# Attention front end: placement of the V projection in PSUM bank `psA`, its semaphore gates, and the order of the ScalarE evacuations

A Trainium2 kernel in raw Bass, reviewed for correctness before it was run.

## The reference

~~~python
import numpy as np
import jax
import jax.numpy as jnp
def _softmax(x, axis=-1):
    return jax.nn.softmax(x, axis=axis)
def _gelu(x):
    return jax.nn.gelu(x, approximate=True)
def _silu(x):
    return jax.nn.silu(x)
def _sigmoid(x):
    return jax.nn.sigmoid(x)
def _layernorm(x, axis=-1, eps=1e-05):
    m = jnp.mean(x, axis=axis, keepdims=True)
    v = jnp.var(x, axis=axis, keepdims=True)
    return (x - m) / jnp.sqrt(v + eps)
def _scatter_add(tgt, idx, src, axis=0):
    return tgt.at[idx].add(src)
def _segment_sum(src, seg, n):
    return jax.ops.segment_sum(src, seg, n)
kernel_name = 'mk_vit_tower_d1_tok_img1024_r4_3bfeac'
def setup_inputs(seed: int=0):
    np.random.seed(seed)
    _w = jnp.asarray
    def _rec_inputs():
        import jax
        import jax.numpy as jnp
        _rk = jax.random.key(seed)
        x = -7.10856e-05 + 0.999911 * jax.random.normal(jax.random.fold_in(_rk, 1), (16, 4, 128, 256), jnp.float32)
        return x
    x = _rec_inputs()
    def _L0_tok_setup():
        import jax, jax.numpy as jnp
        import numpy as np
        NUM_GROUPS = 4
        IN_CHANNELS = 128
        HIDDEN = IN_CHANNELS // 4
        key = jax.random.key(seed)
        ks = jax.random.split(key, 5)
        B, G, C, D = (32, NUM_GROUPS, IN_CHANNELS, 256)
        x = jax.random.normal(ks[0], (B, G, C, D), dtype=jnp.float32)
        w1 = jax.random.normal(ks[1], (HIDDEN, C), dtype=jnp.float32) / np.sqrt(C)
        b1 = jnp.zeros((HIDDEN,), dtype=jnp.float32)
        w2 = jax.random.normal(ks[2], (C * G, HIDDEN), dtype=jnp.float32) / np.sqrt(HIDDEN)
        b2 = jnp.zeros((C * G,), dtype=jnp.float32)
        return {'x': x, 'w1': w1, 'b1': b1, 'w2': w2, 'b2': b2}
    _L0_tok_all = _L0_tok_setup()
    _L0_tok_in = {k: v for k, v in _L0_tok_all.items() if k in ('w1', 'b1', 'w2', 'b2')}
    del _L0_tok_all
    def _L0_attn_setup():
        import jax, jax.numpy as jnp
        import numpy as np
        from math import sqrt
        NUM_HEADS = 16
        key = jax.random.key(seed)
        ks = jax.random.split(key, 5)
        B, S, H = (2, 512, 256)
        scale = 0.02
        return {'x': jax.random.normal(ks[0], (B, S, H), dtype=jnp.float32), 'W_qkv': jax.random.normal(ks[1], (3 * H, H), dtype=jnp.float32) * scale, 'b_qkv': jax.random.normal(ks[2], (3 * H,), dtype=jnp.float32) * scale, 'W_o': jax.random.normal(ks[3], (H, H), dtype=jnp.float32) * scale, 'b_o': jax.random.normal(ks[4], (H,), dtype=jnp.float32) * scale}
    _L0_attn_all = _L0_attn_setup()
    _L0_attn_in = {k: v for k, v in _L0_attn_all.items() if k in ('W_qkv', 'b_qkv', 'W_o', 'b_o')}
    del _L0_attn_all
    def _L0_ffn_setup():
        import jax, jax.numpy as jnp
        import numpy as np
        from jax import lax
        HIDDEN = 256
        INTER = 128
        E = 64
        K = 6
        G = 8
        TG = 4
        NSH = 2
        ISH = INTER * NSH
        def _moe_forward(hidden_states, gate_w, gate_bias, eg_w, eu_w, ed_w, sg_w, su_w, sd_w):
            B, S, H = hidden_states.shape
            x = hidden_states.reshape(-1, H)
            T = x.shape[0]
            shared = jax.nn.silu(x @ sg_w.T) * (x @ su_w.T) @ sd_w.T
            logits = x @ gate_w.T
            scores = jax.nn.sigmoid(logits) + gate_bias
            group_scores = scores.reshape(T, G, E // G).max(axis=-1)
            _, sel_groups = lax.top_k(group_scores, TG)
            group_mask = jnp.zeros((T, G), scores.dtype).at[jnp.arange(T)[:, None], sel_groups].set(1.0)
            mask = jnp.repeat(group_mask, E // G, axis=1)
            masked_scores = scores * mask
            topk_w, topk_i = lax.top_k(masked_scores, K)
            topk_w = topk_w / (topk_w.sum(axis=-1, keepdims=True) + 1e-08)
            comb = jnp.zeros((T, E), x.dtype).at[jnp.arange(T)[:, None], topk_i].add(topk_w)
            h = jax.nn.silu(jnp.einsum('th,eih->eti', x, eg_w)) * jnp.einsum('th,eih->eti', x, eu_w)
            routed = jnp.einsum('eti,ehi,te->th', h, ed_w, comb)
            return (shared + routed).reshape(B, S, H)
        key = jax.random.key(seed)
        ks = jax.random.split(key, 9)
        s = 0.02
        return {'hidden_states': jax.random.normal(ks[0], (1, 256, HIDDEN), jnp.float32), 'gate_w': jax.random.normal(ks[1], (E, HIDDEN), jnp.float32) * s, 'gate_bias': jnp.zeros((E,), jnp.float32), 'eg_w': jax.random.normal(ks[2], (E, INTER, HIDDEN), jnp.float32) * s, 'eu_w': jax.random.normal(ks[3], (E, INTER, HIDDEN), jnp.float32) * s, 'ed_w': jax.random.normal(ks[4], (E, HIDDEN, INTER), jnp.float32) * s, 'sg_w': jax.random.normal(ks[5], (ISH, HIDDEN), jnp.float32) * s, 'su_w': jax.random.normal(ks[6], (ISH, HIDDEN), jnp.float32) * s, 'sd_w': jax.random.normal(ks[7], (HIDDEN, ISH), jnp.float32) * s}
    _L0_ffn_all = _L0_ffn_setup()
    _L0_ffn_in = {k: v for k, v in _L0_ffn_all.items() if k in ('gate_w', 'gate_bias', 'eg_w', 'eu_w', 'ed_w', 'sg_w', 'su_w', 'sd_w')}
    del _L0_ffn_all
    return {'x': x, 'L0_tok_w1': _L0_tok_in['w1'], 'L0_tok_b1': _L0_tok_in['b1'], 'L0_tok_w2': _L0_tok_in['w2'], 'L0_tok_b2': _L0_tok_in['b2'], 'L0_attn_W_qkv': _L0_attn_in['W_qkv'], 'L0_attn_b_qkv': _L0_attn_in['b_qkv'], 'L0_attn_W_o': _L0_attn_in['W_o'], 'L0_attn_b_o': _L0_attn_in['b_o'], 'L0_ffn_gate_w': _L0_ffn_in['gate_w'], 'L0_ffn_gate_bias': _L0_ffn_in['gate_bias'], 'L0_ffn_eg_w': _L0_ffn_in['eg_w'], 'L0_ffn_eu_w': _L0_ffn_in['eu_w'], 'L0_ffn_ed_w': _L0_ffn_in['ed_w'], 'L0_ffn_sg_w': _L0_ffn_in['sg_w'], 'L0_ffn_su_w': _L0_ffn_in['su_w'], 'L0_ffn_sd_w': _L0_ffn_in['sd_w']}
def reference(x, L0_tok_w1, L0_tok_b1, L0_tok_w2, L0_tok_b2, L0_attn_W_qkv, L0_attn_b_qkv, L0_attn_W_o, L0_attn_b_o, L0_ffn_gate_w, L0_ffn_gate_bias, L0_ffn_eg_w, L0_ffn_eu_w, L0_ffn_ed_w, L0_ffn_sg_w, L0_ffn_su_w, L0_ffn_sd_w):
    import jax
    import jax.numpy as jnp
    def _L0_tok_ref(x, w1, b1, w2, b2):
        import jax, jax.numpy as jnp
        import numpy as np
        NUM_GROUPS = 4
        IN_CHANNELS = 128
        HIDDEN = IN_CHANNELS // 4
        B, G, C, D = x.shape
        w = x.sum(axis=1).mean(axis=2)
        h = jax.nn.gelu(w @ w1.T + b1)
        w = h @ w2.T + b2
        w = w.reshape(B, C, G).transpose(2, 0, 1)
        w = jax.nn.softmax(w, axis=0)
        out = jnp.einsum('bgcd,gbc->bcd', x, w)
        return out
    def _L0_attn_ref(x, W_qkv, b_qkv, W_o, b_o):
        import jax, jax.numpy as jnp
        import numpy as np
        from math import sqrt
        NUM_HEADS = 16
        B, S, H = x.shape
        nh = NUM_HEADS
        hd = H // nh
        qkv = x @ W_qkv.T + b_qkv
        Q, K, V = (qkv[..., :H], qkv[..., H:2 * H], qkv[..., 2 * H:])
        Q = Q.reshape(B, S, nh, hd)
        K = K.reshape(B, S, nh, hd)
        V = V.reshape(B, S, nh, hd)
        scores = jnp.einsum('bqhd,bkhd->bhqk', Q, K)
        causal = jnp.tril(jnp.ones((S, S), dtype=bool))
        scores = jnp.where(causal, scores, -jnp.inf)
        probs = jax.nn.softmax(scores / sqrt(hd), axis=-1)
        out = jnp.einsum('bkhd,bhqk->bqhd', V, probs)
        out = out.reshape(B, S, H)
        return out @ W_o.T + b_o
    def _L0_ffn_ref(hidden_states, gate_w, gate_bias, eg_w, eu_w, ed_w, sg_w, su_w, sd_w):
        import jax, jax.numpy as jnp
        import numpy as np
        from jax import lax
        HIDDEN = 256
        INTER = 128
        E = 64
        K = 6
        G = 8
        TG = 4
        NSH = 2
        ISH = INTER * NSH
        def _moe_forward(hidden_states, gate_w, gate_bias, eg_w, eu_w, ed_w, sg_w, su_w, sd_w):
            B, S, H = hidden_states.shape
            x = hidden_states.reshape(-1, H)
            T = x.shape[0]
            shared = jax.nn.silu(x @ sg_w.T) * (x @ su_w.T) @ sd_w.T
            logits = x @ gate_w.T
            scores = jax.nn.sigmoid(logits) + gate_bias
            group_scores = scores.reshape(T, G, E // G).max(axis=-1)
            _, sel_groups = lax.top_k(group_scores, TG)
            group_mask = jnp.zeros((T, G), scores.dtype).at[jnp.arange(T)[:, None], sel_groups].set(1.0)
            mask = jnp.repeat(group_mask, E // G, axis=1)
            masked_scores = scores * mask
            topk_w, topk_i = lax.top_k(masked_scores, K)
            topk_w = topk_w / (topk_w.sum(axis=-1, keepdims=True) + 1e-08)
            comb = jnp.zeros((T, E), x.dtype).at[jnp.arange(T)[:, None], topk_i].add(topk_w)
            h = jax.nn.silu(jnp.einsum('th,eih->eti', x, eg_w)) * jnp.einsum('th,eih->eti', x, eu_w)
            routed = jnp.einsum('eti,ehi,te->th', h, ed_w, comb)
            return (shared + routed).reshape(B, S, H)
        return _moe_forward(hidden_states, gate_w, gate_bias, eg_w, eu_w, ed_w, sg_w, su_w, sd_w)
    h = _L0_tok_ref(x, L0_tok_w1, L0_tok_b1, L0_tok_w2, L0_tok_b2)
    h = h + _L0_attn_ref(_layernorm(h, axis=-1), L0_attn_W_qkv, L0_attn_b_qkv, L0_attn_W_o, L0_attn_b_o)
    h = h + _L0_ffn_ref(_layernorm(h, axis=-1), L0_ffn_gate_w, L0_ffn_gate_bias, L0_ffn_eg_w, L0_ffn_eu_w, L0_ffn_ed_w, L0_ffn_sg_w, L0_ffn_su_w, L0_ffn_sd_w)
    return h
_drawn_inputs = setup_inputs
def setup_inputs(seed=0):
    import zlib
    import numpy as np
    out = dict(_drawn_inputs(seed))
    spreads = {'L0_tok_b1': (0.0, 0.1), 'L0_tok_b2': (0.0, 0.1), 'L0_ffn_gate_bias': (0.0, 0.787)}
    factors = {'L0_attn_b_qkv': 3.736,
     'L0_ffn_gate_w': 6.736,
     'L0_ffn_eg_w': 5.882,
     'L0_ffn_eu_w': 5.801,
     'L0_ffn_ed_w': 5.799,
     'L0_ffn_sg_w': 4.535,
     'L0_ffn_su_w': 4.487,
     'L0_ffn_sd_w': 4.494}
    for name, (base, spread) in spreads.items():
        noise = np.random.default_rng([zlib.crc32(name.encode()), seed]).standard_normal(out[name].shape)
        drawn = base * np.exp(spread * noise) if base else spread * noise
        out[name] = jnp.asarray(drawn.astype(out[name].dtype))
    for name, factor in factors.items():
        out[name] = (out[name] * factor).astype(out[name].dtype)
    return out
~~~

## The kernel before

This version passed the check below.

Parts that the change does not touch are left out, as marked.

~~~python
import concourse.bass as bass
from concourse import mybir
from contextlib import ExitStack
F32 = mybir.dt.float32
BF16 = mybir.dt.bfloat16
I32 = mybir.dt.int32
ALU = mybir.AluOpType
ACT = mybir.ActivationFunctionType
AX = mybir.AxisListType.X
SP, PE, POOL = mybir.EngineType.SP, mybir.EngineType.PE, mybir.EngineType.Pool
SCALAR, VECTOR = mybir.EngineType.Activation, mybir.EngineType.DVE
P = 128
NB = 16
NG = 4
D = 256
KT = D // P
TOKENS = NB * P
HID = 32
HEADS, HD = 16, 16
GH = 4
NGRP = HEADS // GH
E, INTER, TOPK = 64, 128, 6
EG, TOPG = 8, 4
EPS = 1e-5
BIG = 3.0e38
NEG = -1.0e30
REGION = TOKENS + P
SLOTS = E * REGION
ROW = D + 2
W_AT, TO_AT = D, D + 1
NTILES = (TOKENS * TOPK - E) // P + E
U = 12
TURNS = -(-NTILES // U)
FULL = TOKENS * TOPK // P // U
NT = TURNS * U
NTAB = NT + 2
RING = 8
NY = 4
NFIN = 6
NROW = 4
TAIL_AHEAD = 2
DEAD = 20
NOWHERE = 1 << 30
WCOLS = KT * 2 * INTER + D
_at = 0
C_AT = {}
# ... lines 47 to 50 left out
C_COLS = _at
# ... lines 52 to 54 left out
def build(nc, x, w1t, b1, w2t, b2, wqkv, bqkv, wo, bo, gate, gbias, sgu, sd, wexp, const, out):
    ds = bass.ds
    slots_dram = nc.dram_tensor("slot_rows", (SLOTS + DEAD * P, ROW), F32, kind="Internal").ap()
    y_dram = nc.dram_tensor("y_rows", (TOKENS * TOPK + NY * P, D), F32, kind="Internal").ap()
    with ExitStack() as ctx:
        def sb(name, shape, dt=F32):
            return ctx.enter_context(nc.sbuf_tensor(name, shape, dt))
        def psum(name):
            return ctx.enter_context(nc.psum_tensor(name, [P, 512], F32))
        def sem(name):
            return ctx.enter_context(nc.semaphore(name))
# ... lines 66 to 78 left out
        b2_sb = sb("b2_sb", [P, NG])
        wqkv_sb = sb("wqkv_sb", [P, KT, 3 * D])
        bqkv_sb = sb("bqkv_sb", [P, 6])
        bv_wide = sb("bv_wide", [P, KT, P])
# ... lines 83 to 102 left out
        xn = sb("xn", [P, 2, D])
        xnt = sb("xnt", [P, 2, KT, P])
        qt = sb("qt", [P, 2, 2, P])
        kpair = sb("kpair", [P, 2, 2, 2, P])
        bq_small = sb("bq_small", [P, 2])
        bk_half = sb("bk_half", [P, 2, 2])
        vaug = sb("vaug", [P, 2, HEADS, 2 * HD])
        nmax = sb("nmax", [P, GH, GH])
        prob = sb("prob", [P, 2, GH, P])
        probt = sb("probt", [P, 2, GH, P])
        ot_sb = sb("ot_sb", [P, NGRP, P])
        rden = sb("rden", [P, HEADS])
        o_sb = sb("o_sb", [P, D])
# ... lines 116 to 170 left out
        ps = [psum(f"ps{i}") for i in range(8)]
        psQ, psO, psA, psX, psC = ps[0:4], ps[4], ps[5], ps[6], ps[7]
        psS, psT = ps[0:2], ps[2:4]
        psG, psU, psD, psL = ps[0:2], ps[2:4], ps[4:6], ps[4:8]
# ... lines 175 to 183 left out
        for name in ("consts_ready", "sum_act", "sum_dve", "tok_chain", "tok_hid", "tok_tanh",
                     "tok_h", "bv_spread", "bv_projected", "bias_joined", "tok_w", "tok_shift", "tok_exp",
                     "mix_chain", "ln1_done", "xn_transposed", "xnt_ready", "qk_done", "q_ready", "k_ready",
                     "qk_bias", "v_done", "v_ready", "scores_done", "nmax_ready", "exp_done",
                     "prob_transposed", "probt_ready", "pv_done", "ot_ready", "ot_turned", "c2_chain", "o_ready",
                     "o_transposed", "ont_ready", "bias_added", "proj_done", "ln_chain", "x2_ready", "var_ready", "root_ready", "var_eps", "half_set",
                     "x2_transposed", "x2t_ready", "gate_done", "gate_tanh", "g_chain", "score_read", "sel_ready",
# ... lines 191 to 207 left out
        PARTS = ((0, 1), (1, 4), (4, 8), (8, 12), (12, NB))
        PART_AT = {0: 2, 3: 3, 7: 4}
        ACT_SUMS = {-3: (0, 1, 2), -1: (4, 5), 0: (8,), 1: (9,), 2: (10, 11), 3: (12,), 4: (13,), 5: (14,), 6: (15,)}
        DVE_SUMS = {-3: (3,), -1: (6, 7)}
        def part_at(part):
            bank, col = ((psA, 0), (psX, 0), (psC, 0), (psC, E), (psC, E))[part]
            n = PARTS[part][1] - PARTS[part][0]
            return bank[0:HID, col:col + n], bank[:, col:col + NG * n]
        TABLES = 4
        MUL_AT = {2: 1, 8: 2, 13: 3}
# ... lines 218 to 240 left out
        def _(sp):
# ... lines 242 to 251 left out
            load_image(3)
            sp.dma_start(wqkv_sb[:], wqkv).then_inc(weights_in["wqkv"], 16)
            sp.dma_start(bqkv_sb[:], bqkv).then_inc(weights_in["bqkv"], 16)
            sp.dma_start(wo_sb[:], wo).then_inc(weights_in["wo"], 16)
# ... lines 256 to 322 left out
                ahead = TAIL_AHEAD if b == NB else 0
                if ahead:
                    pool.wait_ge(S("row_ready"), e + 1)
                    scatter(range(ahead))
                if -2 < b <= NB:
                    pool.wait_ge(S("var_ready"), b + 4 if b < 0 else 2 * b + 4 if b <= 12 else b + 16)
                    roots(0 if has(b + 3) else 1, 2 if has(b - 1) else 1, b + 4)
                if has(e):
                    pool.wait_ge(S("row_ready"), e + 1)
                    pool.sem_inc(S("pool_step"), 1)
                    scatter(range(ahead, TOPK))
            image_loop(pool, step, -2, NB + 2)
            pool.wait_ge(S("tab_ready"), TABLES)
            def scatter_tile(i, q, t, tail):
                a = q % NY
                turn = U // NY * i + q // NY
                pool.wait_ge(S("y_ready"), t + 1)
                wait(pool, y_out[a], 16 * turn)
                pool.sem_inc(S("pool_step"), 1)
                nc.gpsimd.indirect_dma_start(
                    out=y_dram,
                    out_offset=bass.IndirectOffsetOnAxis(ap=xring[:, q, TO_AT:TO_AT + 1].bitcast(I32), axis=0),
                    in_=y[:, a, :], in_offset=None, bounds_check=TOKENS * TOPK + NY * P - 1,
                    oob_is_err=False).then_inc(y_out[a], 16)
            tile_loop(pool, POOL, scatter_tile, 0, 0)
        @block.scalar
        def _(act):
            summed = [0]
            def sum_image(b):
                act.wait_ge(x_in[min(b, 3 + b // 4)], 16)
                if summed[0]:
                    act.wait_ge(S("sum_act"), summed[0])
                summed[0] += 1
                nc.scalar.activation(junk, x_sb[:, b, :, :].rearrange("p g d -> p (g d)"), ACT.Identity,
                                     accum_out=xsum[:, b:b + 1]).then_inc(S("sum_act"), 1)
            def mixing_tanh(part):
                lo, hi = PARTS[part]
                act.wait_ge(S("tok_hid"), 2 * part + 1)
                nc.scalar.activation(gel[:, 3, lo:hi], gel[:, 2, lo:hi], ACT.Tanh, scale=0.7978845608028654).then_inc(
                    S("tok_tanh"), 1)
            def mixing_exp(part):
                lo, hi = PARTS[part]
                act.wait_ge(S("tok_shift"), part + 1)
                nc.scalar.activation(wexpd[:, lo:hi, :], wshift[:, lo:hi, :], ACT.Exp).then_inc(S("tok_exp"), 1)
            sum_image(0)
            mixing_tanh(0)
            sum_image(1)
            mixing_exp(0)
            sum_image(2)
            def shared_silu(j):
                for m in range(2):
                    act.wait_ge(S("gu_done"), 4 * j + m + 1)
                    wait(act, S("sh_chain"), 2 * (j - 1) + m + 1)
                    nc.scalar.activation(sth[:, m, :], psG[m][:], ACT.Silu).then_inc(S("gu_silu"), 1)
            def step(b, par):
                a, v, cc, d, q = b + 2, b + 1, b - 1, b - 2, 1 - par
                if b == 1:
                    mixing_exp(2)
                def exp(img, g):
                    n, sp = NGRP * img + g, g % 2
                    act.wait_ge(S("nmax_ready"), n + 1)
                    wait(act, S("prob_transposed"), n - 1)
                    for j in range(GH):
                        last = nc.scalar.activation(prob[:, sp, j, :], psQ[g][:, j * P:(j + 1) * P], ACT.Exp,
                                                    bias=nmax[:, g, j:j + 1])
                    last.then_inc(S("exp_done"), 1)
                def turn(g):
                    n, sp = NGRP * b + g, g % 2
                    act.wait_ge(S("prob_transposed"), n + 1)
                    wait(act, S("pv_done"), n - 1)
                    nc.scalar.copy(probt[:, sp].rearrange("p a k -> p (a k)"), psQ[g][:]).then_inc(
                        S("probt_ready"), 1)
                def keys(m):
                    for half in range(2):
                        last = nc.scalar.activation(kpair[:, par, m, half, :], psA[:, (2 + m) * P:(3 + m) * P],
                                                    ACT.Identity, bias=bk_half[:, m, half:half + 1],
                                                    scale=c("half")[:, half:half + 1])
                    last.then_inc(S("k_ready"), 1)
                def queries(m):
                    nc.scalar.activation(qt[:, par, m, :], psA[:, m * P:(m + 1) * P], ACT.Identity,
                                         bias=bq_small[:, m:m + 1], scale=HD ** -0.5).then_inc(S("q_ready"), 1)
                if has(b):
                    turn(0)
                    turn(1)
                if has(v):
                    act.wait_ge(S("v_done"), v + 1)
                    wait(act, S("pv_done"), NGRP * (v - 1))
                    nc.scalar.copy(vaug[:, q, :, 0:HD], psA[:, 0:D].rearrange("p (h d) -> p h d", d=HD)).then_inc(
                        S("v_ready"), 1)
                if has(b):
                    exp(b, 2)
                    exp(b, 3)
                for img in ACT_SUMS.get(b, ()):
                    sum_image(img)
                if b > 1 and b - 1 in PART_AT:
                    mixing_exp(PART_AT[b - 1])
                if has(d):
                    act.wait_ge(S("x2_transposed"), d + 1)
                    nc.scalar.copy(x2t_all[:, d, :], psX[:, 0:D]).then_inc(S("x2t_ready"), 1)
                if has(cc):
                    act.wait_ge(S("o_transposed"), cc + 1)
                    wait(act, S("proj_done"), cc)
                    nc.scalar.copy(ont[:].rearrange("p a k -> p (a k)"), psC[:, 0:D]).then_inc(S("ont_ready"), 1)
                if has(a):
                    act.wait_ge(S("xn_transposed"), a + 1)
                    wait(act, S("v_done"), a - 1)
                    nc.scalar.copy(xnt[:, par].rearrange("p a k -> p (a k)"), psA[:, 0:D]).then_inc(
                        S("xnt_ready"), 1)
                if b == -2:
                    mixing_tanh(1)
                    mixing_exp(1)
                if has(d):
                    act.wait_ge(S("gate_done"), d + 1)
                    wait(act, S("score_read"), d)
                    nc.scalar.activation(gth[:], psX[:, 0:E], ACT.Tanh, scale=0.5).then_inc(S("gate_tanh"), 1)
                if has(b):
                    turn(2)
                    turn(3)
                if has(v):
                    exp(v, 0)
                    exp(v, 1)
                if has(a):
                    if b == -2:
                        act.wait_ge(S("qk_bias"), 2)
                    act.wait_ge(S("qk_done"), a + 1)
                    wait(act, S("scores_done"), NGRP * (a - 1))
                    for m in range(2):
                        keys(m)
                    for m in range(2):
                        queries(m)
                if has(b):
                    act.wait_ge(S("pv_done"), NGRP * (b + 1))
                    wait(act, S("ot_turned"), b)
                    nc.scalar.copy(ot_sb[:].rearrange("p a k -> p (a k)"), psO[:]).then_inc(S("ot_ready"), 1)
                if b in PART_AT:
                    mixing_tanh(PART_AT[b])
                if isinstance(b, int) and b == NB + 1:
                    shared_silu(0)
            image_loop(act, step, -2, NB + 1)
            act.wait_ge(S("tab_ready"), TABLES)
            nc.scalar.activation(silu[:, 0, :], silu[:, 1, :], ACT.Silu)
            def tile_step(i, q, t, tail):
                u = t + 1
                if not tail:
                    act.wait_ge(S("xt_done"), u + 1)
                    wait(act, S("up_done"), u - 1)
                    nc.scalar.copy(xt[:, (q + 1) % 2].rearrange("p a k -> p (a k)"),
                                   psT[(q + 1) % 2][:, 0:D]).then_inc(S("xt_ready"), 1)
                if has(t, 0, NT) and not tail:
                    act.wait_ge(S("up_done"), t + 1)
                    wait(act, S("h_ready"), t - 1)
                    nc.scalar.activation(silu[:, q % 2, :], psS[q % 2][:, 0:INTER], ACT.Silu).then_inc(
                        S("silu_done"), 1)
                if has(t - 1, 0, NT):
                    act.wait_ge(S("h_turned"), t)
                    wait(act, S("down_done"), t - 2)
                    nc.scalar.copy(ht[:, (q + 1) % 2, :], ps[4 + (q + 1) % 2][:, 0:P]).then_inc(S("ht_ready"), 1)
            tile_loop(act, SCALAR, tile_step, -1, 1)
            for j in range(1, 4):
                shared_silu(j)
            for b in range(NB):
                act.wait_ge(S("fin_ready"), b + 1)
                act.dma_start(out[b * P:(b + 1) * P, :], h_all[:, b, :]).then_inc(stored, 16)
            act.wait_ge(stored, 16 * NB)
        @block.vector
        def _(dve):
            tok = [0]
            def link(ins, chain, base, count):
                count[0] += 1
                ins.then_inc(S(chain), 1)
                dve.wait_ge(S(chain), base + count[0])
            def start(chain):
                dve.sem_clear(S(chain))
                return [0]
            nc.vector.memset(ones_b[:], 1.0)
            nc.vector.memset(selsum[:, 0:E], 0.0)
            nc.vector.memset(selsum[:, E:E + 1], float(DEAD - NY))
            nc.vector.memset(gmx[:, EG:], BIG)
            nc.vector.memset(masked[:, :, E:], BIG)
            nc.vector.memset(vaug[:, :, :, HD + 1:], 0.0)
            nc.vector.memset(nt_f[:, 0:1], 1.0)
            nc.vector.memset(tabf[:, 0:1], -1.0)
            nc.vector.memset(slot_i[:], 0)
            nc.vector.memset(vaug[:, :, :, HD:HD + 1], 1.0)
            def sum_image(b):
                dve.wait_ge(x_in[min(b, 3 + b // 4)], 16)
                nc.vector.reduce_sum(xsum[:, b:b + 1], x_sb[:, b, :, :].rearrange("p g d -> p (g d)"),
                                     axis=AX).then_inc(S("sum_dve"), 1)
            def lk(ins):
                link(ins, "tok_chain", 0, tok)
            def hidden(part):
                lo, hi = PARTS[part]
                at = part_at(part)[0]
                dve.wait_ge(weights_in["b1"], 16)
                dve.wait_ge(S("tok_h"), part + 1)
                g = [gel[:, k, lo:hi] for k in range(5)]
                lk(nc.vector.tensor_scalar(g[0], at, 1.0 / D, b1_sb[:, 0:1], ALU.mult, ALU.add))
                lk(nc.vector.tensor_tensor(g[1], g[0], g[0], ALU.mult))
                lk(nc.vector.tensor_scalar(g[1], g[1], 0.044715, 1.0, ALU.mult, ALU.add))
                nc.vector.tensor_tensor(g[2], g[0], g[1], ALU.mult).then_inc(S("tok_hid"), 1)
            def constants():
                dve.wait_ge(const_in, 16)
                nc.vector.tensor_copy(ident_b[:], ident)
                for k in range(GH):
                    nc.vector.tensor_copy(causal_b[:, k, :], c("causal"))
                nc.vector.tensor_copy(before_b[:], c("before"))
                nc.vector.tensor_copy(upto_b[:], c("upto", E)).then_inc(S("consts_ready"), 1)
            def gelu(part):
                lo, hi = PARTS[part]
                g = [gel[:, k, lo:hi] for k in range(5)]
                dve.wait_ge(S("tok_tanh"), part + 1)
                nc.vector.scalar_tensor_tensor(out=g[4], in0=g[3], scalar=1.0, in1=g[0],
                                               op0=ALU.add, op1=ALU.mult).then_inc(S("tok_hid"), 1)
            def shift(part):
                lo, hi = PARTS[part]
                n, at = hi - lo, part_at(part)[1]
                dve.wait_ge(S("tok_w"), part + 1)
                dve.wait_ge(weights_in["b2"], 16)
                lk(nc.vector.scalar_tensor_tensor(
                    out=wtok[:, lo:hi, :], in0=at.rearrange("p (g b) -> p b g", g=NG), scalar=0.5,
                    in1=b2_sb[:].unsqueeze(1).to_broadcast([P, n, NG]), op0=ALU.mult, op1=ALU.add))
# ... lines 544 to 576 left out
            def nmax_of(b, g):
                dve.wait_ge(S("scores_done"), NGRP * b + g + 1)
                nc.vector.tensor_reduce(nmax[:, g, :], psQ[g][:].rearrange("p (a k) -> p a k", a=GH), axis=AX,
                                        op=ALU.max, negate=True).then_inc(S("nmax_ready"), 1)
            o3 = psX[:].rearrange("p (h d) -> p h d", d=2 * HD)
            def den_of(cc):
                dve.wait_ge(S("ot_turned"), cc + 1)
                nc.vector.reciprocal(rden[:], o3[:, :, HD:HD + 1].rearrange("p h o -> p (h o)")).then_inc(
                    S("c2_chain"), 1)
            def normalise(cc):
                dve.wait_ge(S("c2_chain"), cc + 1)
                wait(dve, S("o_transposed"), cc)
                nc.vector.tensor_tensor(o_sb[:].rearrange("p (h d) -> p h d", d=HD), o3[:, :, 0:HD],
                                        rden[:].unsqueeze(2).to_broadcast([P, HEADS, HD]), ALU.mult).then_inc(
                    S("o_ready"), 1)
            ROUTE = 12
# ... lines 593 to 785 left out
            dve.wait_ge(weights_in["bqkv"], 16)
            nc.vector.tensor_scalar(bq_small[:], bqkv_sb[:, 0:2], HD ** -0.5, None, ALU.mult).then_inc(S("qk_bias"), 1)
            nc.vector.tensor_tensor(bk_half[:], bqkv_sb[:, 2:4].unsqueeze(2).to_broadcast([P, 2, 2]),
                                    c("half").unsqueeze(1).to_broadcast([P, 2, 2]), ALU.mult).then_inc(S("qk_bias"), 1)
# ... lines 790 to 879 left out
        def _(pe):
            def mm(*a, **k):
                return nc.tensor.matmul(*a, **k)
            def both(dst, lhs, rhs):
                for k in range(KT):
                    last = mm(dst, lhs(k), rhs(k), start=k == 0, stop=k == KT - 1)
# ... lines 886 to 893 left out
            def mixing_out(part):
                lo, hi = PARTS[part]
                n, at = hi - lo, part_at(part)[1]
                pe.wait_ge(weights_in["w2"], 16)
                pe.wait_ge(S("tok_hid"), 2 * part + 2)
                for g in range(NG):
                    last = mm(at[:, g * n:(g + 1) * n], w2_sb[:, g, :], gel[:, 4, lo:hi], start=True, stop=True)
                last.then_inc(S("tok_w"), 1)
            mixing_in(0)
            mixing_out(0)
            mixing_in(1)
            pe.wait_ge(S("consts_ready"), 1)
            def shared_up(j, m):
                pe.wait_ge(S("x2t_ready"), 4 * j + 4)
                x4 = x2t_all[:, 4 * j:4 * j + 4, :]
                both((psG + psU)[m][:], lambda k: sgu_sb[:, k, m * P:(m + 1) * P],
                     lambda k: x4[:, :, k * P:(k + 1) * P]).then_inc(S("gu_done"), 1)
            def shared_down(j):
                pe.wait_ge(S("sh_chain"), 2 * j + 2)
                for n in range(4):
                    wait(pe, S("h2_ready"), 4 * j + n - 1)
                    both(psD[n % 2][:, 0:D], lambda k: sht[:, j % 2, k, n * P:(n + 1) * P],
                         lambda k: sd_sb[:, k, :]).then_inc(S("shared_done"), 1)
            FIRST_CHUNK = {(NB, 2): 0, (NB, 3): 1, (NB + 1, 2): 2, (NB + 2, 1): 3}
            def shared_between(b, k):
                part = FIRST_CHUNK.get((b, k)) if isinstance(b, int) else None
                if part is not None:
                    shared_up(0, part)
            def step(b, par):
                a, v, cc, d, e, q = b + 2, b + 1, b - 1, b - 2, b - 3, 1 - par
                if b == 2:
                    pe.wait_ge(weights_in["gate"], 16)
                if b == NB:
                    for name in ("sgu", "sd"):
                        pe.wait_ge(weights_in[name], 16)
                def scores(img, pair, p):
                    if pair == 0:
                        pe.wait_ge(S("k_ready"), 2 * img + 2)
                        pe.wait_ge(S("q_ready"), 2 * img + 2)
                    for i in range(2):
                        wait(pe, S("probt_ready"), NGRP * (img - 1) + 2 * pair + 1 + i)
                        mm(psQ[2 * pair + i][:], ident_b[:], causal_b[:].rearrange("p a k -> p (a k)"), start=True,
                           stop=False)
                    for m in range(2):
                        for i in range(2):
                            at = 32 * (2 * pair + i)
                            last = mm(psQ[2 * pair + i][:, m * 2 * P:(m + 1) * 2 * P], qt[at:at + 32, p, m, :],
                                      kpair[at:at + 32, p, m, :, :].rearrange("p a k -> p (a k)"),
                                      start=False, stop=m == 1)
                            if m == 1:
                                last.then_inc(S("scores_done"), 1)
                def turn(g):
                    n, sp = NGRP * b + g, g % 2
                    pe.wait_ge(S("exp_done"), n + 1)
                    for j in range(GH):
                        last = nc.tensor.transpose(psQ[g][:, j * P:(j + 1) * P], prob[:, sp, j, :], ident)
                    last.then_inc(S("prob_transposed"), 1)
                def pv(g):
                    n, sp = NGRP * b + g, g % 2
                    pe.wait_ge(S("probt_ready"), n + 1)
                    if g == 0:
                        pe.wait_ge(S("v_ready"), b + 1)
                        wait(pe, S("ot_ready"), b)
                    for j in range(GH):
                        last = mm(psO[32 * j:32 * j + 32, g * P:(g + 1) * P], vaug[:, par, 2 * g + j % 2 + 8 * (j // 2), :],
                                  probt[:, sp, j, :], start=True, stop=True)
                    last.then_inc(S("pv_done"), 1)
                def two(dst, src, done):
                    for k in range(KT):
                        last = nc.tensor.transpose(dst[:, k * P:(k + 1) * P], src[:, k * P:(k + 1) * P], ident)
                    last.then_inc(S(done), 1)
                def project():
                    for m in (2, 3, 0, 1):
                        last = both(psA[:, m * P:(m + 1) * P], lambda k: wqkv_sb[:, k, m * P:(m + 1) * P],
                                    lambda k: xnt[:, par, k, :])
                    last.then_inc(S("qk_done"), 1)
                if has(b):
                    scores(b, 1, par)
                    turn(0)
                    turn(1)
                if has(cc):
                    pe.wait_ge(S("ot_ready"), cc + 1)
                    wait(pe, S("gate_tanh"), cc - 1)
                    for g in range(NGRP):
                        last = nc.tensor.transpose(psX[:, g * P:(g + 1) * P], ot_sb[:, g, :], ident)
                    last.then_inc(S("ot_turned"), 1)
                if has(v):
                    pe.wait_ge(S("q_ready"), 2 * v + 2)
                    both(psA[:, 0:D], lambda k: xnt[:, q, k, :], lambda k: wqkv_sb[:, k, 2 * D:3 * D]).then_inc(
                        S("v_done"), 1)
                if has(e):
                    pe.wait_ge(S("sel_ready"), e + 1)
                    if b in PART_AT:
                        mixing_in(PART_AT[b])
                    if b - 1 in PART_AT:
                        mixing_out(PART_AT[b - 1])
                    mm(psC[:, 0:E], before_b[:], sel_b[:, q, :], start=True, stop=False)
                    mm(psC[:, 0:E], ones_b[:], selsum[:, 0:E], start=False, stop=True).then_inc(S("pos_done"), 1)
                if has(b):
                    pv(0)
                shared_between(b, 0)
                if has(d):
                    pe.wait_ge(S("x2_ready"), d + 1)
                    wait(pe, S("o_ready"), min(cc + 1, NB))
                    two(psX, row_of(d)[:, 0, :], "x2_transposed")
                if has(b):
                    pv(1)
                if has(cc):
                    pe.wait_ge(S("o_ready"), cc + 1)
                    wait(pe, S("key_read"), e + 1)
                    if has(e) and b in PART_AT:
                        pe.wait_ge(S("tok_hid"), 2 * PART_AT[b] + 1)
                    if has(e) and b - 1 in PART_AT:
                        pe.wait_ge(S("tok_shift"), PART_AT[b - 1] + 1)
                    two(psC, o_sb, "o_transposed")
                if has(a):
                    pe.wait_ge(S("ln1_done"), a + 1)
                    wait(pe, S("v_ready"), a)
                    two(psA, xn[:, par, :], "xn_transposed")
                shared_between(b, 1)
                if b == -2:
                    mixing_out(1)
                    pe.wait_ge(weights_in["wqkv"], 16)
                if b == 0:
                    mixing_in(2)
                if has(v):
                    scores(v, 0, q)
                if has(d):
                    pe.wait_ge(S("x2t_ready"), d + 1)
                    both(psX[:, 0:E], lambda k: x2t_all[:, d, k * P:(k + 1) * P], lambda k: gate_sb[:, k, :]).then_inc(
                        S("gate_done"), 1)
                if has(b):
                    turn(2)
                if has(cc):
                    pe.wait_ge(S("ont_ready"), cc + 1)
                    wait(pe, S("x2_ready"), cc)
                    both(psC[:, D:2 * D], lambda k: ont[:, k, :], lambda k: wo_sb[:, k, :]).then_inc(
                        S("proj_done"), 1)
                if has(b):
                    turn(3)
                if has(a):
                    pe.wait_ge(S("xnt_ready"), a + 1)
                    project()
                if has(b):
                    pv(2)
                shared_between(b, 2)
                if has(b):
                    pv(3)
                shared_between(b, 3)
                if b == -2:
                    pe.wait_ge(S("bv_spread"), 1)
                    pe.wait_ge(weights_in["wo"], 16)
                    both(psC[:, 0:D], lambda k: bv_wide[:, k, :], lambda k: wo_sb[:, k, :]).then_inc(
                        S("bv_projected"), 1)
                if b == 0:
                    mixing_out(2)
            image_loop(pe, step, -2, NB + 2)
            pe.wait_ge(S("counted"), NB)
            pe.wait_ge(S("key_read"), NB)
            mm(psX[0:E, 0:1], selsum[:, 0:E], ones_b[:, 0:1], start=True, stop=True)
            mm(psX[0:E, 1:2], selsum[:, 1:E + 1], ones_b[:, 0:1], start=True, stop=True)
            mm(psX[0:1, E:2 * E], ones_b[:, 0:1], selsum[:, 0:E], start=True, stop=True).then_inc(S("t_count"), 1)
            pe.wait_ge(S("t_rows"), 1)
            mm(psX[0:E, 0:1], upto_b[:], nt_b[:], start=True, stop=True).then_inc(S("t_cum"), 1)
            pe.wait_ge(S("t_rows"), 2)
            for k in range(3):
                mm(psX[0:1, k * NTAB:(k + 1) * NTAB], nt_f[:, k:k + 1], past[:], start=True, stop=True)
            mm(psC[0:1, 0:NTAB], nt_f[:, 3:4], past[:], start=True, stop=True).then_inc(S("t_past"), 1)
            shared_down(0)
            pe.wait_ge(S("tab_ready"), TABLES)
            pe.wait_ge(S("h2_ready"), 4)
            slots = {}
            def tile_step(i, q, t, tail):
                u = t + 1
                if not tail:
                    uq = (q + 1) % U
                    pe.wait_ge(xt_in[uq], 16 * (i + (q + 1) // U) + 16)
                    wait(pe, S("xt_ready"), u - 1)
                    for k in range(KT):
                        last = nc.tensor.transpose(psT[uq % 2][:, k * P:(k + 1) * P],
                                                   xring[:, uq, k * P:(k + 1) * P], ident)
                    last.then_inc(S("xt_done"), 1)
                def slot_of(first, n):
                    row_at = slot_i[0:1, ds(first + 2, n)]
                    return loaded(row_at, PE, (RING - 1,) * n)
                if q <= 0:
                    slots.clear()
                    if q == 0:
                        slots.update(zip((-2, -1, 0), slot_of(t - 2, 3)))
                if has(t, 0, NT) and not tail:
                    pe.wait_ge(S("xt_ready"), t + 1)
                    pe.wait_ge(w_in[q], 16 * i + 16)
                    wait(pe, S("h_ready"), t - 1)
                    both(psS[q % 2][:, 0:2 * INTER], lambda k: xt[:, q % 2, k, :],
                         lambda k: wring[:, ds(slots[q], 1), k * 2 * INTER:(k + 1) * 2 * INTER]).then_inc(
                        S("up_done"), 1)
                    if q + 1 < U:
                        slots[q + 1], = slot_of(t + 1, 1)
                v = t - 1
                if has(v, 0, NT) and not (tail and q):
                    vq = (q - 1) % 2
                    pe.wait_ge(S("h_ready"), v + 1)
                    wait(pe, S("ht_ready"), v - 1)
                    nc.tensor.transpose(ps[4 + vq][:, 0:P], hm[:, vq, :], ident).then_inc(S("h_turned"), 1)
                v = t - 2
                if has(v, 0, NT):
                    vq = q % 2
                    pe.wait_ge(S("ht_ready"), v + 1)
                    wait(pe, S("y_ready"), v - 1)
                    mm(ps[6 + vq][:, 0:D], ht[:, vq, :], wring[:, ds(slots[q - 2], 1), KT * 2 * INTER:WCOLS],
                       start=True, stop=True).then_inc(S("down_done"), 1)
            last = tile_loop(pe, PE, tile_step, -1, 2)
            pe.wait_ge(S("y_ready"), U * last + U)
            pe.wait_ge(S("xt_ready"), U * last + (U + 1))
            def late_up(j, m):
                if j > 1:
                    if m < 2:
                        pe.wait_ge(S("gu_silu"), 2 * (j - 1) + m + 1)
                    else:
                        pe.wait_ge(S("sh_chain"), 2 * (j - 1) + m - 1)
                both((psG + psU)[m][:], lambda k: sgu_sb[:, k, m * P:(m + 1) * P],
                     lambda k: x2t_all[:, 4 * j:4 * j + 4, k * P:(k + 1) * P]).then_inc(S("gu_done"), 1)
            def late_down(j):
                pe.wait_ge(S("sh_chain"), 2 * j + 2)
                for n in range(4):
                    b = 4 * j + n
                    if b >= 8:
                        pe.wait_ge(S("fin_pair"), 2 * (b - 4) + 2)
                    mm(psL[b % 4][:, 0:D], ident, h_all[:, b, :], start=True, stop=False)
                    for k in range(KT):
# ... lines 1124 to 1136 left out
_ARGS = ("x", "w1t", "b1", "w2t", "b2", "wqkv", "bqkv", "wo", "bo", "gate", "gbias", "sgu", "sd", "wexp",
         "const")
def kernel(x, L0_tok_w1, L0_tok_b1, L0_tok_w2, L0_tok_b2, L0_attn_W_qkv, L0_attn_b_qkv, L0_attn_W_o, L0_attn_b_o,
# ... lines 1140 to 1154 left out
    put("before", p[:, None] < p[None, :])
    put("half", p[:, None] // HD % 2 == np.arange(2)[None, :])
    put("ebase", np.arange(E)[None, :] * REGION + P + 1)
    at = (np.arange(NB)[None, :, None] * P + p[:, None, None]) * TOPK + np.arange(TOPK)
# ... lines 1159 to 1168 left out
    head = 2 * (slot // GH) + slot % 2 + 8 * (slot % GH // 2)
    order = (head[:, None] * HD + np.arange(HD)).reshape(-1)
    bqkv = np.asarray(L0_attn_b_qkv)
    bqkv = np.concatenate([bqkv[0:2 * D], bqkv[2 * D:][order]])
# ... lines 1173 to 1182 left out
    aps = [nc.dram_tensor(n, arrays[n].shape, mybir.dt.from_np(arrays[n].dtype), kind="ExternalInput").ap()
           for n in _ARGS]
    out = nc.dram_tensor("out", (TOKENS, D), F32, kind="ExternalOutput").ap()
# ... lines 1186 to 1189 left out
~~~

## The change

The V projection moves from columns 0:256 of `psA` to columns 256:512, the half that held the keys. TensorE can then start V as soon as the keys are evacuated, and can transpose the next normalised image into columns 0:256 as soon as the queries are evacuated. The wait for the V copy moves down to `project()`, which is the first writer of the upper half again. ScalarE copies `psO` out before the keys and queries, so the attention output is released earlier.

~~~diff
--- before.py
+++ after.py
@@ -406,9 +406,9 @@
                     turn(1)
                 if has(v):
                     act.wait_ge(S("v_done"), v + 1)
                     wait(act, S("pv_done"), NGRP * (v - 1))
-                    nc.scalar.copy(vaug[:, q, :, 0:HD], psA[:, 0:D].rearrange("p (h d) -> p h d", d=HD)).then_inc(
+                    nc.scalar.copy(vaug[:, q, :, 0:HD], psA[:, D:2 * D].rearrange("p (h d) -> p h d", d=HD)).then_inc(
                         S("v_ready"), 1)
                 if has(b):
                     exp(b, 2)
                     exp(b, 3)
@@ -440,8 +440,12 @@
                     turn(3)
                 if has(v):
                     exp(v, 0)
                     exp(v, 1)
+                if has(b):
+                    act.wait_ge(S("pv_done"), NGRP * (b + 1))
+                    wait(act, S("ot_turned"), b)
+                    nc.scalar.copy(ot_sb[:].rearrange("p a k -> p (a k)"), psO[:]).then_inc(S("ot_ready"), 1)
                 if has(a):
                     if b == -2:
                         act.wait_ge(S("qk_bias"), 2)
                     act.wait_ge(S("qk_done"), a + 1)
@@ -449,12 +453,8 @@
                     for m in range(2):
                         keys(m)
                     for m in range(2):
                         queries(m)
-                if has(b):
-                    act.wait_ge(S("pv_done"), NGRP * (b + 1))
-                    wait(act, S("ot_turned"), b)
-                    nc.scalar.copy(ot_sb[:].rearrange("p a k -> p (a k)"), psO[:]).then_inc(S("ot_ready"), 1)
                 if b in PART_AT:
                     mixing_tanh(PART_AT[b])
                 if isinstance(b, int) and b == NB + 1:
                     shared_silu(0)
@@ -977,10 +977,10 @@
                     for g in range(NGRP):
                         last = nc.tensor.transpose(psX[:, g * P:(g + 1) * P], ot_sb[:, g, :], ident)
                     last.then_inc(S("ot_turned"), 1)
                 if has(v):
-                    pe.wait_ge(S("q_ready"), 2 * v + 2)
-                    both(psA[:, 0:D], lambda k: xnt[:, q, k, :], lambda k: wqkv_sb[:, k, 2 * D:3 * D]).then_inc(
+                    pe.wait_ge(S("k_ready"), 2 * v + 2)
+                    both(psA[:, D:2 * D], lambda k: xnt[:, q, k, :], lambda k: wqkv_sb[:, k, 2 * D:3 * D]).then_inc(
                         S("v_done"), 1)
                 if has(e):
                     pe.wait_ge(S("sel_ready"), e + 1)
                     if b in PART_AT:
@@ -1007,9 +1007,9 @@
                         pe.wait_ge(S("tok_shift"), PART_AT[b - 1] + 1)
                     two(psC, o_sb, "o_transposed")
                 if has(a):
                     pe.wait_ge(S("ln1_done"), a + 1)
-                    wait(pe, S("v_ready"), a)
+                    wait(pe, S("q_ready"), 2 * a)
                     two(psA, xn[:, par, :], "xn_transposed")
                 shared_between(b, 1)
                 if b == -2:
                     mixing_out(1)
@@ -1032,8 +1032,9 @@
                 if has(b):
                     turn(3)
                 if has(a):
                     pe.wait_ge(S("xnt_ready"), a + 1)
+                    wait(pe, S("v_ready"), a)
                     project()
                 if has(b):
                     pv(2)
                 shared_between(b, 2)
~~~

## The check

The check is the build for the chip, then a run in the instruction-level simulator with its race detector on. The run must end, and the outputs must be finite and agree with the reference within bounds. The ways it can end:

A. it passes
B. a data race: two accesses to the same memory (SBUF, PSUM or DRAM) that nothing orders, a PSUM bank conflict among them
C. a semaphore race: a wait that different increments can meet, or an increment or clear that is not ordered with a wait and can change what the wait sees
D. deadlock or hang: instructions wait on each other for ever, whether the build finds the cycle, the simulator stops, or the run times out
E. NaN or inf turns up in an output or on the way
F. wrong values: finite, but they differ from the reference by more than the check allows
G. a read of memory that was never written or still holds another tile's data, or an access out of bounds
H. the build refuses the kernel: no space, an operand or instruction that the hardware rules do not allow, or a check of the builder such as low-precision accumulation
I. the chip stops the program with an error

## The review, before the run

**Data hazards by column in `psA` (ps[5]).**
- Keys read 256:512. V overwrites them after `pe.wait_ge(S("k_ready"), 2 * v + 2)`. `keys(m)` increments once per m, so image v ends at 2v+2. Safe.
- Queries read 0:256. The next transposes overwrite them after `wait(pe, S("q_ready"), 2 * a)`. With a = v+1 this is 2v+2, both query reads of image v. Safe.
- The V copy reads 256:512. `project()` overwrites all 512 columns after `wait(pe, S("v_ready"), a)`, and image v brings `v_ready` to v+1 = a. Safe.
- The xnt copy reads 0:256, and `project()` still waits for `xnt_ready`. Safe.
- A `start=True` clears written bits over the whole bank but not the data. The queries still waiting in 0:256 therefore keep their values.

**The bank itself.** The halves are disjoint in columns, but both lie in one 2 KiB bank and on all 128 partitions. The Trainium skill's "PSUM — Partial Sum Buffer" page says a TensorE write and a ScalarE read in the same bank and quadrant collide even at disjoint columns, so they must be ordered by bank. The old gates gave that order: V waited for `q_ready`, and the transposes waited for `v_ready`. The new gates need another edge to replace each.

*V write against query reads.* ScalarE runs `keys(0)`, `keys(1)`, `queries(0)`, `queries(1)`.
- At b = -1, v = 0, neither `has(b)` nor `has(cc)` holds on TensorE. V is the step's first work and waits only for `k_ready` >= 2.
- That value arrives when `keys(1)` ends, exactly when ScalarE starts `queries(0)` from `psA[:, 0:P]`. TensorE writes `psA[:, D:2 * D]` meanwhile, and nothing orders the two.
- In steady state, TensorE first passes `turn(0)` and `turn(1)`, which wait for `exp_done`. Those exps precede the keys in ScalarE's previous step.
- It then passes `pe.wait_ge(S("ot_ready"), cc + 1)`. The `ot_sb` copy used to follow the queries, so this wait implied they were done. The change moves the copy ahead of the keys, so that edge is gone too.

*Transpose write against V copy.* After V, TensorE reaches `two(psA, xn[:, par, :], "xn_transposed")`, which waits for `ln1_done` and `q_ready` of the previous image.
- The V copy on ScalarE starts at `v_done` and reads 256:512.
- At b = -1, no wait on the V copy lies between V and these transposes.
- In steady state, `pv(0)` and `pv(1)` wait for `probt_ready`, whose copies precede the V copy. `v_ready` is waited for only as b+1, the earlier image.
- This pair is also unordered.

In the rest of the visible kernel, `psT` and `psL` use half a bank each. The old `psA` sequence was strictly serial.

**Deadlock.** ScalarE now waits for `pv_done` 4(b+1) before the keys of a. TensorE reaches `pv(3)` needing `turn(3)` and, for `project()`, the V copy and the xnt copy. All of these come earlier in the same ScalarE step. The scores of v use keys and queries from the previous step. No cycle.

**Other buffers.**
- `ot_sb` is reused after `wait(act, S("ot_turned"), b)`, and `psO` after `ot_ready` b. Safe.
- `vaug`, `xnt`, `qt` and `kpair` keep their two-slot guards.
- Each changed semaphore still has a single incrementing engine, and increments per image are unchanged.
- Source and destination columns of V agree, both `D:2 * D`. Shapes and numerics are unchanged.

**Least trusted place:** V gated by `k_ready` while the queries are read from the same bank, first at b = -1. A pass would require the detector to compare only byte ranges in PSUM.

A 12%, B 81%, C 1%, D 2%, E 0.5%, F 1.5%, G 0.5%, H 0.5%, I 1%

Forecast: B

## The result

The version failed with a data race.

~~~text
PsumBankConflict: PSUM bank conflict (core 0): PE WRITE(ps5) and the earlier Activation READ(ps5) both use PSUM bank 5, partitions 0-31, and nothing orders them: the earlier instruction is Activation instruction #14 and engine PE is only synchronized with Activation instructions through #12. Two engines may not access one 2048-byte PSUM bank within the same 32-partition quadrant at the same time, reads included and whether or not their bytes overlap (here partitions 0-127 on Activation and 0-127 on PE): the bank is one single-ported RAM per partition and the hardware does not arbitrate. On trn2 the NEFF runs to completion and NRT reports TRAINIUM_NC_ERROR_TYPE_PSUM_COLLISION (NRT_EXEC_COMPLETED_WITH_ERR, code 1004), a colliding read can return corrupted data and a colliding Activation or DVE write is mostly dropped; measured for every pairing of a PE write, an Activation read or write and a DVE read or write in one block, clean across quadrants and across banks. Order the two with a semaphore wait, or put them on different banks. (neuron-cc's scheduler fences such pairs, in a pass concourse does not run; Tile serializes the accesses to each PSUM bank.)
Prior Instruction I-5030 : ACT Activation out=[dt.float32@qt_set+128:[[512, 128], [1, 128]]] in=[dt.float32@ps5_set+128:[[512, 128], [1, 128]], dt.float32@bq_small_set+1:[[2, 128], [1, 1]], 0.25, 0] func=ActivationFunctionType.Identity  update:S[q_ready]++1
Current Instruction I-9679 :  PE Matmult wait:S[k_ready]>=2 out=[dt.float32@ps5_set+256:[[512, 128], [1, 256]]] in=[dt.float32@wqkv_sb_set+512:[[1536, 128], [1, 256]], dt.float32@xnt_set:[[512, 128], [1, 128]]] start_tensor_calc=True stop_tensor_calc=False tile_size=(128, 128) tile_position=(0, 0) 
~~~

## The repair

A later version passed the same check. Against the failing version:

~~~diff
--- before.py
+++ after.py
@@ -401,19 +401,19 @@
                 def queries(m):
                     nc.scalar.activation(qt[:, par, m, :], psA[:, m * P:(m + 1) * P], ACT.Identity,
                                          bias=bq_small[:, m:m + 1], scale=HD ** -0.5).then_inc(S("q_ready"), 1)
                 if has(b):
                     turn(0)
                     turn(1)
                 if has(v):
                     act.wait_ge(S("v_done"), v + 1)
                     wait(act, S("pv_done"), NGRP * (v - 1))
-                    nc.scalar.copy(vaug[:, q, :, 0:HD], psA[:, D:2 * D].rearrange("p (h d) -> p h d", d=HD)).then_inc(
+                    nc.scalar.copy(vaug[:, q, :, 0:HD], psA[:, 0:D].rearrange("p (h d) -> p h d", d=HD)).then_inc(
                         S("v_ready"), 1)
                 if has(b):
                     exp(b, 2)
                     exp(b, 3)
                 for img in ACT_SUMS.get(b, ()):
                     sum_image(img)
                 if b > 1 and b - 1 in PART_AT:
                     mixing_exp(PART_AT[b - 1])
                 if has(d):
@@ -972,20 +972,20 @@
                     turn(0)
                     turn(1)
                 if has(cc):
                     pe.wait_ge(S("ot_ready"), cc + 1)
                     wait(pe, S("gate_tanh"), cc - 1)
                     for g in range(NGRP):
                         last = nc.tensor.transpose(psX[:, g * P:(g + 1) * P], ot_sb[:, g, :], ident)
                     last.then_inc(S("ot_turned"), 1)
                 if has(v):
-                    pe.wait_ge(S("k_ready"), 2 * v + 2)
-                    both(psA[:, D:2 * D], lambda k: xnt[:, q, k, :], lambda k: wqkv_sb[:, k, 2 * D:3 * D]).then_inc(
+                    pe.wait_ge(S("q_ready"), 2 * v + 2)
+                    both(psA[:, 0:D], lambda k: xnt[:, q, k, :], lambda k: wqkv_sb[:, k, 2 * D:3 * D]).then_inc(
                         S("v_done"), 1)
                 if has(e):
                     pe.wait_ge(S("sel_ready"), e + 1)
                     if b in PART_AT:
                         mixing_in(PART_AT[b])
                     if b - 1 in PART_AT:
                         mixing_out(PART_AT[b - 1])
                     mm(psC[:, 0:E], before_b[:], sel_b[:, q, :], start=True, stop=False)
                     mm(psC[:, 0:E], ones_b[:], selsum[:, 0:E], start=False, stop=True).then_inc(S("pos_done"), 1)
@@ -1002,19 +1002,19 @@
                     pe.wait_ge(S("o_ready"), cc + 1)
                     wait(pe, S("key_read"), e + 1)
                     if has(e) and b in PART_AT:
                         pe.wait_ge(S("tok_hid"), 2 * PART_AT[b] + 1)
                     if has(e) and b - 1 in PART_AT:
                         pe.wait_ge(S("tok_shift"), PART_AT[b - 1] + 1)
                     two(psC, o_sb, "o_transposed")
                 if has(a):
                     pe.wait_ge(S("ln1_done"), a + 1)
-                    wait(pe, S("q_ready"), 2 * a)
+                    wait(pe, S("v_ready"), a)
                     two(psA, xn[:, par, :], "xn_transposed")
                 shared_between(b, 1)
                 if b == -2:
                     mixing_out(1)
                     pe.wait_ge(weights_in["wqkv"], 16)
                 if b == 0:
                     mixing_in(2)
                 if has(v):
                     scores(v, 0, q)
@@ -1027,19 +1027,18 @@
                 if has(cc):
                     pe.wait_ge(S("ont_ready"), cc + 1)
                     wait(pe, S("x2_ready"), cc)
                     both(psC[:, D:2 * D], lambda k: ont[:, k, :], lambda k: wo_sb[:, k, :]).then_inc(
                         S("proj_done"), 1)
                 if has(b):
                     turn(3)
                 if has(a):
                     pe.wait_ge(S("xnt_ready"), a + 1)
-                    wait(pe, S("v_ready"), a)
                     project()
                 if has(b):
                     pv(2)
                 shared_between(b, 2)
                 if has(b):
                     pv(3)
                 shared_between(b, 3)
                 if b == -2:
                     pe.wait_ge(S("bv_spread"), 1)
~~~

## Which parts matter

Each of these was run through the same check:

- the repair without its part at lines 1036 to 1036 (from `wait(pe, S("v_ready"), a)`) of the failing version: passed the check
- only the part of the repair at lines 981 to 982 (from `pe.wait_ge(S("k_ready"), 2 * v + 2)`) of the failing version: failed with a data race ("PsumBankConflict: PSUM bank conflict (core 0): Activation READ(ps5) and the earlier PE WRITE(ps5) both use PSUM bank 5, partitions 0-31, and nothing orders them: the earlier instruction is PE instruction #26 and engine Activation is only synchronized with PE instructions through #24. Two engines may not access one 2048-byte PSUM bank within the same 32-partition quadrant at the same time, reads included and whether or not their bytes overlap (here partitions 0-127 on PE and 0-127 on Activation): the bank is one single-ported RAM per partition and the har")
- the repair without its part at lines 410 to 410 (from `nc.scalar.copy(vaug[:, q, :, 0:HD], psA[:, D:2 * D].rearrange("p (h d)`) of the failing version: gave wrong values ("output 0 (16, 128, 256): relative error 1.424e-01 (under 2e-2 is asked for); farthest at (4, 0, 57): -2.8570492267608643 for 1.7488374710083008")
- the repair without its part at lines 1011 to 1011 (from `wait(pe, S("q_ready"), 2 * a)`) of the failing version: failed with a data race ("PsumBankConflict: PSUM bank conflict (core 0): Activation READ(ps5) and the earlier PE WRITE(ps5) both use PSUM bank 5, partitions 0-31, and nothing orders them: the earlier instruction is PE instruction #26 and engine Activation is only synchronized with PE instructions through #24. Two engines may not access one 2048-byte PSUM bank within the same 32-partition quadrant at the same time, reads included and whether or not their bytes overlap (here partitions 0-127 on PE and 0-127 on Activation): the bank is one single-ported RAM per partition and the har")
- only the part of the repair at lines 410 to 410 (from `nc.scalar.copy(vaug[:, q, :, 0:HD], psA[:, D:2 * D].rearrange("p (h d)`) of the failing version: failed with a data race, as before
- only the part of the repair at lines 1011 to 1011 (from `wait(pe, S("q_ready"), 2 * a)`) of the failing version: failed with a data race, as before

## Why

**The fault.** V is projected into `psA[:, D:2 * D]` as soon as the keys have been evacuated:

`pe.wait_ge(S("k_ready"), 2 * v + 2)`

The queries still lie in columns 0:256 of the same bank, and ScalarE reads them after the keys. The columns differ, but `psA` is `ps[5]`, one 2 KiB bank, and both accesses cover partitions 0-127.

**The message, counted out.** ScalarE's early instructions are:
- #1 to #5: `sum_image(0)`, `mixing_tanh(0)`, `sum_image(1)`, `mixing_exp(0)`, `sum_image(2)`.
- Trip b = -2: the `xnt` copy is #6, `mixing_tanh(1)` #7 and `mixing_exp(1)` #8.
- The same trip, a = 0: the four key activations are #9 to #12, and `queries(0)` and `queries(1)` are #13 and #14.

The second `k_ready` increment sits on #12. On trip b = -1, v = 0, TensorE waits for `k_ready` >= 2, so it is synchronised through #12 only. It writes `ps5_set+256` while #14, which reads `ps5_set+128`, is unordered with it. These are the two instructions printed.

**A second unordered pair.** `wait(pe, S("q_ready"), 2 * a)` lets the transposes of the next image write columns 0:256 while ScalarE still copies V out of 256:512. The first message stops before this pair. The run with only lines 981-982 repaired exposes it: an Activation read of `ps5` against PE #26, with Activation synchronised through PE #24. That message is cut before the instructions are named. It fits `v_done` on the last V matmul followed by the two transposes, if each `mixing_in`, left out above, issues one matmul.

**What the repair does.**
- `pe.wait_ge(S("q_ready"), 2 * v + 2)` puts V after both query reads, and after the key reads, which come earlier on ScalarE.
- `wait(pe, S("v_ready"), a)` puts the transposes after the V copy.

Both waits are on increments of the reading instructions themselves, so this is a cure and not a silencing. Each is needed. With only line 1011 restored, the run failed with a race as before. With everything but line 1011 restored, the run failed with the same cut message, an Activation read of `ps5` against PE #26.

**The other lines.**
- Line 410 must match the columns that V is written to. Without it the copy reads 256:512, which holds keys, and the run gave wrong values with relative error 1.424e-01. Alone, it left the race.
- Removing `wait(pe, S("v_ready"), a)` before `project()` is only tidying. The repair passed with that wait kept, since the transposes have already waited for the same value.
- The earlier `ot_sb` copy stays in the passing version. On trip b = -1 neither `has(b)` nor `has(cc)` holds, so it plays no part in the reported conflict.

**Not settled.** Lines 981-982 change the gate and the columns together, so no run separates them. By the code, V could stay in 256:512 with the two old gates and still be ordered (not run). Whether the old place of the `ot_sb` copy would have ordered V against the queries on later trips was also not run; by the code, trip b = -1, the first that issues V, fails either way.

## On a chip

Yes, it can do harm where the accesses meet in time: the tool message and the skill's PSUM page say that the hardware does not arbitrate, that the run ends with status 1004, and that a colliding read can return wrong data, disjoint columns included. Here the queries, and through the second pair V, could be corrupted. How often the accesses would overlap on a chip is shown by no run.

## The review in hindsight

The review was right, and predicted the reported pair and trip. The deciding step was to go on after the column check had closed every pair as "Safe", and to ask what orders the two engines by bank: "both lie in one 2 KiB bank and on all 128 partitions". It then looked for a substitute edge and chose b = -1, where V "is the step's first work and waits only for `k_ready` >= 2".

It also named the second pair, the transposes against the V copy, which a partial repair later exposed.

Its remark that moving the `ot_sb` copy removes an edge is a sound reading for trips from b = 1 on, where `has(cc)` holds on TensorE. The passing version keeps that move, so it is not itself a fault. The review's finding of no cycle from that move agrees with the passing run.

## What to carry to other kernels

When a change splits one PSUM bank so that one engine fills one half while another drains the other, check the order by bank and 32-partition quadrant, not by column. When a gate is moved to an earlier semaphore, check that every read and write of that bank and quadrant by another engine is still ordered with the gated write, including accesses issued after the one that increments the semaphore. Test the first trips of a pipelined loop, where waits that belong to other stages are absent and cannot supply the order by accident. If a stage moves to other columns, move its reader too: the run that left the reader behind gave finite wrong values.
